# Softmax normalisation folded into the probability transposes through per-head diagonal matrices, with a two-slot context accumulator in PSUM

A Trainium2 kernel in raw Bass, reviewed for correctness before it was run.

## The reference

~~~python
import numpy as np
import jax
import jax.numpy as jnp
def _softmax(x, axis=-1):
    return jax.nn.softmax(x, axis=axis)
def _gelu(x):
    return jax.nn.gelu(x, approximate=True)
def _silu(x):
    return jax.nn.silu(x)
def _sigmoid(x):
    return jax.nn.sigmoid(x)
def _layernorm(x, axis=-1, eps=1e-05):
    m = jnp.mean(x, axis=axis, keepdims=True)
    v = jnp.var(x, axis=axis, keepdims=True)
    return (x - m) / jnp.sqrt(v + eps)
def _scatter_add(tgt, idx, src, axis=0):
    return tgt.at[idx].add(src)
def _segment_sum(src, seg, n):
    return jax.ops.segment_sum(src, seg, n)
kernel_name = 'mk_seq_postln_d1_jaxref_r4_f63afd'
def setup_inputs(seed: int=0):
    np.random.seed(seed)
    _w = jnp.asarray
    def _L0_attn_setup():
        import jax, jax.numpy as jnp
        import numpy as np
        import math
        D = 512
        H = 16
        KV = 4
        DH = D // H
        REP = H // KV
        LAMBDA_INIT = 0.8 - 0.6 * math.exp(-0.3 * 0)
        ROPE_BASE = 10000.0
        EPS = 1e-05
        def _rope(x, cos, sin):
            x1, x2 = (x[..., ::2], x[..., 1::2])
            c = cos[None, None]
            s = sin[None, None]
            o1 = x1 * c - x2 * s
            o2 = x1 * s + x2 * c
            return jnp.stack([o1, o2], axis=-1).reshape(x.shape)
        def _forward(x, Wq, Wk, Wv, Wo, lambda_q1, lambda_k1, lambda_q2, lambda_k2, gn_w, gn_b):
            B, T, _ = x.shape
            q = (x @ Wq).reshape(B, T, H, 2 * DH).transpose(0, 2, 1, 3)
            k = (x @ Wk).reshape(B, T, KV, 2 * DH).transpose(0, 2, 1, 3)
            v = (x @ Wv).reshape(B, T, KV, 2 * DH).transpose(0, 2, 1, 3)
            q1, q2 = (q[..., :DH], q[..., DH:])
            k1, k2 = (k[..., :DH], k[..., DH:])
            inv = 1.0 / ROPE_BASE ** (jnp.arange(0, DH, 2, dtype=jnp.float32) / DH)
            freqs = jnp.arange(T, dtype=jnp.float32)[:, None] * inv[None, :]
            cos, sin = (jnp.cos(freqs), jnp.sin(freqs))
            q1, q2 = (_rope(q1, cos, sin), _rope(q2, cos, sin))
            k1, k2 = (_rope(k1, cos, sin), _rope(k2, cos, sin))
            k1 = jnp.repeat(k1, REP, axis=1)
            k2 = jnp.repeat(k2, REP, axis=1)
            v = jnp.repeat(v, REP, axis=1)
            mask = jnp.triu(jnp.full((T, T), -jnp.inf, dtype=x.dtype), k=1)[None, None]
            scale = 1.0 / math.sqrt(DH)
            s1 = jnp.einsum('bhtd,bhsd->bhts', q1, k1) * scale + mask
            s2 = jnp.einsum('bhtd,bhsd->bhts', q2, k2) * scale + mask
            a1 = jax.nn.softmax(s1, axis=-1)
            a2 = jax.nn.softmax(s2, axis=-1)
            lam = jnp.exp(jnp.sum(lambda_q1 * lambda_k1)) - jnp.exp(jnp.sum(lambda_q2 * lambda_k2)) + LAMBDA_INIT
            diff = a1 - lam * a2
            out = jnp.einsum('bhts,bhsd->bhtd', diff, v)
            out = out.transpose(0, 2, 1, 3)
            mean = jnp.mean(out, axis=(1, 3), keepdims=True)
            var = jnp.var(out, axis=(1, 3), keepdims=True)
            out = (out - mean) * jax.lax.rsqrt(var + EPS)
            out = out * gn_w.reshape(1, 1, H, 2 * DH) + gn_b.reshape(1, 1, H, 2 * DH)
            out = out.reshape(B, T, 2 * H * DH) * (1.0 - LAMBDA_INIT)
            return out @ Wo
        key = jax.random.key(seed)
        ks = jax.random.split(key, 12)
        B, T = (1, 512)
        s = 0.02
        return {'x': jax.random.normal(ks[0], (B, T, D), jnp.float32), 'Wq': jax.random.normal(ks[1], (D, 2 * H * DH), jnp.float32) * s, 'Wk': jax.random.normal(ks[2], (D, 2 * KV * DH), jnp.float32) * s, 'Wv': jax.random.normal(ks[3], (D, 2 * KV * DH), jnp.float32) * s, 'Wo': jax.random.normal(ks[4], (2 * H * DH, D), jnp.float32) * s, 'lambda_q1': jax.random.normal(ks[5], (DH,), jnp.float32) * 0.1, 'lambda_k1': jax.random.normal(ks[6], (DH,), jnp.float32) * 0.1, 'lambda_q2': jax.random.normal(ks[7], (DH,), jnp.float32) * 0.1, 'lambda_k2': jax.random.normal(ks[8], (DH,), jnp.float32) * 0.1, 'gn_w': jnp.ones((2 * H * DH,), jnp.float32), 'gn_b': jnp.zeros((2 * H * DH,), jnp.float32)}
    _L0_attn_in = _L0_attn_setup()
    def _L0_ffn_setup():
        import jax, jax.numpy as jnp
        import numpy as np
        B, S, H = (4, 512, 512)
        I = 352
        E = 8
        K = 2
        key = jax.random.key(seed)
        ks = jax.random.split(key, 5)
        sc_h = 1.0 / np.sqrt(H)
        sc_i = 1.0 / np.sqrt(I)
        return {'hidden_states': jax.random.normal(ks[0], (B, S, H), dtype=jnp.float32), 'gate_w': jax.random.normal(ks[1], (E, H), dtype=jnp.float32) * sc_h, 'w_gate': jax.random.normal(ks[2], (E, H, I), dtype=jnp.float32) * sc_h, 'w_up': jax.random.normal(ks[3], (E, H, I), dtype=jnp.float32) * sc_h, 'w_down': jax.random.normal(ks[4], (E, I, H), dtype=jnp.float32) * sc_i}
    _L0_ffn_in = _L0_ffn_setup()
    _d = {'L0_attn_x': _L0_attn_in['x'], 'L0_attn_Wq': _L0_attn_in['Wq'], 'L0_attn_Wk': _L0_attn_in['Wk'], 'L0_attn_Wv': _L0_attn_in['Wv'], 'L0_attn_Wo': _L0_attn_in['Wo'], 'L0_attn_lambda_q1': _L0_attn_in['lambda_q1'], 'L0_attn_lambda_k1': _L0_attn_in['lambda_k1'], 'L0_attn_lambda_q2': _L0_attn_in['lambda_q2'], 'L0_attn_lambda_k2': _L0_attn_in['lambda_k2'], 'L0_attn_gn_w': _L0_attn_in['gn_w'], 'L0_attn_gn_b': _L0_attn_in['gn_b'], 'L0_ffn_gate_w': _L0_ffn_in['gate_w'], 'L0_ffn_w_gate': _L0_ffn_in['w_gate'], 'L0_ffn_w_up': _L0_ffn_in['w_up'], 'L0_ffn_w_down': _L0_ffn_in['w_down']}
    _x0 = _d['L0_attn_x']
    _d['L0_attn_x'] = jax.random.normal(jax.random.fold_in(jax.random.key(seed), 1), (8, 512, 512), dtype=_x0.dtype)
    del _x0
    return _d
def reference(L0_attn_x, L0_attn_Wq, L0_attn_Wk, L0_attn_Wv, L0_attn_Wo, L0_attn_lambda_q1, L0_attn_lambda_k1, L0_attn_lambda_q2, L0_attn_lambda_k2, L0_attn_gn_w, L0_attn_gn_b, L0_ffn_gate_w, L0_ffn_w_gate, L0_ffn_w_up, L0_ffn_w_down):
    def _L0_attn_ref(x, Wq, Wk, Wv, Wo, lambda_q1, lambda_k1, lambda_q2, lambda_k2, gn_w, gn_b):
        import jax, jax.numpy as jnp
        import numpy as np
        import math
        D = 512
        H = 16
        KV = 4
        DH = D // H
        REP = H // KV
        LAMBDA_INIT = 0.8 - 0.6 * math.exp(-0.3 * 0)
        ROPE_BASE = 10000.0
        EPS = 1e-05
        def _rope(x, cos, sin):
            x1, x2 = (x[..., ::2], x[..., 1::2])
            c = cos[None, None]
            s = sin[None, None]
            o1 = x1 * c - x2 * s
            o2 = x1 * s + x2 * c
            return jnp.stack([o1, o2], axis=-1).reshape(x.shape)
        def _forward(x, Wq, Wk, Wv, Wo, lambda_q1, lambda_k1, lambda_q2, lambda_k2, gn_w, gn_b):
            B, T, _ = x.shape
            q = (x @ Wq).reshape(B, T, H, 2 * DH).transpose(0, 2, 1, 3)
            k = (x @ Wk).reshape(B, T, KV, 2 * DH).transpose(0, 2, 1, 3)
            v = (x @ Wv).reshape(B, T, KV, 2 * DH).transpose(0, 2, 1, 3)
            q1, q2 = (q[..., :DH], q[..., DH:])
            k1, k2 = (k[..., :DH], k[..., DH:])
            inv = 1.0 / ROPE_BASE ** (jnp.arange(0, DH, 2, dtype=jnp.float32) / DH)
            freqs = jnp.arange(T, dtype=jnp.float32)[:, None] * inv[None, :]
            cos, sin = (jnp.cos(freqs), jnp.sin(freqs))
            q1, q2 = (_rope(q1, cos, sin), _rope(q2, cos, sin))
            k1, k2 = (_rope(k1, cos, sin), _rope(k2, cos, sin))
            k1 = jnp.repeat(k1, REP, axis=1)
            k2 = jnp.repeat(k2, REP, axis=1)
            v = jnp.repeat(v, REP, axis=1)
            mask = jnp.triu(jnp.full((T, T), -jnp.inf, dtype=x.dtype), k=1)[None, None]
            scale = 1.0 / math.sqrt(DH)
            s1 = jnp.einsum('bhtd,bhsd->bhts', q1, k1) * scale + mask
            s2 = jnp.einsum('bhtd,bhsd->bhts', q2, k2) * scale + mask
            a1 = jax.nn.softmax(s1, axis=-1)
            a2 = jax.nn.softmax(s2, axis=-1)
            lam = jnp.exp(jnp.sum(lambda_q1 * lambda_k1)) - jnp.exp(jnp.sum(lambda_q2 * lambda_k2)) + LAMBDA_INIT
            diff = a1 - lam * a2
            out = jnp.einsum('bhts,bhsd->bhtd', diff, v)
            out = out.transpose(0, 2, 1, 3)
            mean = jnp.mean(out, axis=(1, 3), keepdims=True)
            var = jnp.var(out, axis=(1, 3), keepdims=True)
            out = (out - mean) * jax.lax.rsqrt(var + EPS)
            out = out * gn_w.reshape(1, 1, H, 2 * DH) + gn_b.reshape(1, 1, H, 2 * DH)
            out = out.reshape(B, T, 2 * H * DH) * (1.0 - LAMBDA_INIT)
            return out @ Wo
        return _forward(x, Wq, Wk, Wv, Wo, lambda_q1, lambda_k1, lambda_q2, lambda_k2, gn_w, gn_b)
    def _L0_ffn_ref(hidden_states, gate_w, w_gate, w_up, w_down):
        import jax, jax.numpy as jnp
        import numpy as np
        B, S, H = (4, 512, 512)
        I = 352
        E = 8
        K = 2
        b, s, h = hidden_states.shape
        x = hidden_states.reshape(-1, h)
        router_logits = x @ gate_w.T
        routing_weights = jax.nn.softmax(router_logits, axis=-1)
        topk_w, topk_i = jax.lax.top_k(routing_weights, K)
        topk_w = topk_w / jnp.sum(topk_w, axis=-1, keepdims=True)
        out = jnp.zeros_like(x)
        for e in range(w_gate.shape[0]):
            w_e = jnp.sum(jnp.where(topk_i == e, topk_w, 0.0), axis=-1)
            gated = jax.nn.silu(x @ w_gate[e]) * (x @ w_up[e])
            out = out + w_e[:, None] * (gated @ w_down[e])
        return out.reshape(b, s, h)
    x = L0_attn_x
    x = _layernorm(x + _L0_attn_ref(x, L0_attn_Wq, L0_attn_Wk, L0_attn_Wv, L0_attn_Wo, L0_attn_lambda_q1, L0_attn_lambda_k1, L0_attn_lambda_q2, L0_attn_lambda_k2, L0_attn_gn_w, L0_attn_gn_b), axis=-1)
    x = _layernorm(x + _L0_ffn_ref(x, L0_ffn_gate_w, L0_ffn_w_gate, L0_ffn_w_up, L0_ffn_w_down), axis=-1)
    return x
_drawn_inputs = setup_inputs
def setup_inputs(seed=0):
    import zlib
    import numpy as np
    out = dict(_drawn_inputs(seed))
    spreads = {'L0_attn_gn_w': (1.0, 0.2), 'L0_attn_gn_b': (0.0, 0.1)}
    factors = {'L0_attn_lambda_k1': 3.094, 'L0_attn_lambda_q2': 3.78, 'L0_attn_lambda_k2': 8.0}
    for name, (base, spread) in spreads.items():
        noise = np.random.default_rng([zlib.crc32(name.encode()), seed]).standard_normal(out[name].shape)
        drawn = base * np.exp(spread * noise) if base else spread * noise
        out[name] = jnp.asarray(drawn.astype(out[name].dtype))
    for name, factor in factors.items():
        out[name] = (out[name] * factor).astype(out[name].dtype)
    return out
~~~

## The kernel before

This version passed the check below.

Parts that the change does not touch are left out, as marked.

~~~python
from contextlib import ExitStack
import math
import numpy as np
import concourse.bass as bass
from concourse import mybir
F32 = mybir.dt.float32
F32R = mybir.dt.float32r
BF16 = mybir.dt.bfloat16
I32 = mybir.dt.int32
U32 = mybir.dt.uint32
ALU = mybir.AluOpType
ACT = mybir.ActivationFunctionType
AX = mybir.AxisListType.X
P = 128
B, T, D = 8, 512, 512
H, KV, DH = 16, 4, 32
HD = 2 * DH
RK = H // KV
NT = T // P
DC = D // P
FC = H * HD // P
E, TOPK, I = 8, 2, 352
N = B * T
R = N + P
MT = (TOPK * N + E * (P - 1)) // P + 1
MT += MT % 2
IC = [(o, min(P, I - o)) for o in range(0, I, P)]
GE = 32
EARLY = 16
ROUND = 8
SLOTS = 3
WCOLS = DC * 2 * I + len(IC) * D
WFULL = DC * 2 * I + 2 * D
EPS = 1e-5
LAMBDA_INIT = 0.8 - 0.6 * math.exp(-0.3 * 0)
NEG = -3.0e38
UNITS = [(0, (0, 1)), (0, (2, 3)), (1, (0, 1)), (1, (2, 3))] + [(i, (h,)) for i in (2, 3) for h in range(RK)]
NU = len(UNITS)
UB = NU * KV
assert UB % 6 == 0
LAG_T, LAG_V = 3, 4
LAST_OF = {1: 0, 3: 1, 7: 2, 11: 3}
SEQ = [("q", 2), ("q", 3), ("k", 1), ("q", 4), ("q", 5), ("q", 6), ("q", 7), ("k", 0), ("q", 0), ("q", 1), ("v", 0), ("v", 1)]
PER = len(SEQ)
NGRP = PER - 2
HEAD = [("k", 0), ("q", 0), ("q", 1), ("v", 0), ("v", 1)]
LEAD = len(HEAD)
FILL_STEPS = [
# ... lines 49 to 61 left out
THIS_BATCH = 7
GROUP_COUNT = 64
X_ROUND = 27
OPROJ = [14, 17, 19, 20, 21, 22, 24, 25, 26, 27, 28, 29, 31, 32, 33, 34]
CHUNK_STEPS = [41, 24, 41, 37, 43, 43, 54, 55]
NORM0 = 12
LAST_STEPS = [26, 24, 30, 31] + CHUNK_STEPS[4:]
HEADC = FC // 2
DONE = OPROJ[-1]
EARLY_GN, EARLY_NORM = DONE, [37, 38, 40, 41]
EARLY_PE = {42: [(0, 0)], 43: [(0, 1)], 44: [(1, 0)], 45: [(1, 1)], 46: [(2, 0)], 47: [(2, 1)]}
TAIL_PE = {9: [("gn", 0)], DONE + 12: [("rank", 0)]}
# ... lines 74 to 79 left out
TAIL_ORDER = [("gn", 0)] + [("oproj", i) for i in range(NT)] \
    + [("xT", i) for i in range(NT)] + [("lgT", 0), ("logits", 0), ("rank", 0)]
TAIL_N = len(TAIL_ORDER)
def layer_kernel(nc, x, xT_d, wT_d, wv_d, wo_d, lam_d, gnw_d, gnb_d, gate_d, wg_d, wu_d, wd_d,
                 rope_d, ident_d, identb_d, maskb_d, tri_d, avg_d, small_d, pick8_d, plan_d, out):
    x1_dram = nc.dram_tensor("x1_rows", [N, D], F32, kind="Internal").ap()
    xs_dram = nc.dram_tensor("expert_in_rows", [E * R, D], F32, kind="Internal").ap()
    ys_dram = nc.dram_tensor("expert_out_rows", [MT * P, D], F32, kind="Internal").ap()
    wsplit_dram = nc.dram_tensor("wqk_split", [P, NGRP, DC, 2, P], F32, kind="Internal").ap()
    parts_dram = nc.dram_tensor("parts_rows", [2, 2, P, T], F32, kind="Internal").ap()
    with ExitStack() as keep:
        def sbk(name, shape, dt=F32):
            return keep.enter_context(nc.sbuf_tensor(name, shape, dt))
# ... lines 93 to 103 left out
        with nc.sbuf_tensor("xh", [P, DC, T], F32R) as xh:
            with nc.sbuf_tensor("xl", [P, DC, T], F32R) as xl:
                pass
            with nc.sbuf_tensor("x_next", [P, DC, T], F32) as x_next:
                pass
        w_raw = [sbk("w_raw0", [P, WCOLS])]
        ew_in = [keep.enter_context(nc.semaphore(f"expert_w_in{e}")) for e in range(E)]
# ... lines 111 to 124 left out
        x_raw_in = keep.enter_context(nc.semaphore("x_raw_in"))
        x_early_in = keep.enter_context(nc.semaphore("x_early_in"))
        with ExitStack() as weights:
            w_hi = weights.enter_context(nc.sbuf_tensor("w_hi", [P, SLOTS * WCOLS], F32R))
            w_lo = weights.enter_context(nc.sbuf_tensor("w_lo", [P, SLOTS * WCOLS], F32R))
# ... lines 130 to 132 left out
def attention_block(nc, x, xT_d, wT_d, wv_d, wo_d, lam_d, gnw_d, gnb_d, gate_d, rope_d,
# ... lines 134 to 136 left out
    with ExitStack() as ctx:
        def sb(name, shape, dt=F32):
            return ctx.enter_context(nc.sbuf_tensor(name, shape, dt))
        def pb(name, shape, dt=F32):
            return ctx.enter_context(nc.psum_tensor(name, shape, dt))
        def sem(name):
            return ctx.enter_context(nc.semaphore(name))
        with nc.sbuf_tensor("half_sums", [P, NT, D], F32) as half_sums:
# ... lines 145 to 170 left out
        vnext = sb("vnext", [P, NT, KV * HD])
        vals = [sb(f"vals{r}", [P, NT, HD]) for r in range(KV)]
        neg_max = [sb(f"neg_max{r}", [P, 4]) for r in range(3)]
        sums = [sb(f"sums{r}", [P, NT, 2, RK]) for r in range(2)]
        rsum = [sb(f"rsum{r}", [P, NT, 2, RK]) for r in range(2)]
        rho = [sb(f"rho{r}", [P, NT, RK]) for r in range(2)]
        expd = [sb(f"expd{r}", [P, 1024]) for r in range(3)]
        mixed = [sb(f"mixed{r}", [P, 512]) for r in range(3)]
        probsT = [sb(f"probsT{r}", [P, NT - 1 + r, 2, 2, P]) for r in range(2)]
        rwide = [sb(f"rwide{r}", [P, RK * HD]) for r in range(2)]
        scale = sb("scale", [P, 2, P])
        ctxT = [sb(f"ctxT{r}", [P, FC, T]) for r in range(2)]
        bn = sb("bn", [P, FC, 6])
        st = sb("st", [P, FC, 2])
        sq = sb("sq", [P, FC])
        gst = sb("gst", [P, FC, 2])
        gvar = sb("gvar", [P, FC])
        gsd = sb("gsd", [P, FC])
        grs = sb("grs", [P, FC])
        gsc = sb("gsc", [P, FC])
# ... lines 191 to 211 left out
        S = [pb(f"S{r}", [P, 1024]) for r in range(2)]
        PTp = pb("PTp", [P, 512])
        O = pb("O", [P, 2, 2, P])
# ... lines 215 to 236 left out
        hi_done = sem("hi_done")
        lo_done = sem("lo_done")
        parts_out = [sem(f"parts_out{r}") for r in range(2)]
        stacked = [sem(f"stacked{r}") for r in range(2)]
        scores_ready = sem("scores_ready")
        max_ready = sem("max_ready")
        exp_done = sem("exp_done")
        rsum_step = sem("rsum_step")
        rho_step = sem("rho_step")
        rwide_ready = sem("rwide_ready")
        scale_out = sem("scale_out")
        mix_ready = sem("mix_ready")
        pT_full = sem("pT_full")
        pT_out = sem("pT_out")
        ctx_full = sem("ctx_full")
        ctx_scaled = sem("ctx_scaled")
        tail_full = sem("tail_full")
        tail_act = sem("tail_act")
        tail_dve = sem("tail_dve")
        t_step = sem("t_step")
# ... lines 257 to 290 left out
        NEARLY, NCONST = 4, 8
        PLAN_COLS = 2 * E + E * E + MT * E
# ... lines 293 to 295 left out
        def apart(e):
            e.sem_inc(waited, 1)
        def at_least(e, s, v):
            if not isinstance(v, int) or v > 0:
                e.wait_ge(s, v)
        raw_flat = [w[:].rearrange("p a b -> p (a b)") for w in ctxT]
        GW = DC * P
# ... lines 303 to 309 left out
        HOME = {("k", 0): in_kT[0], ("q", 0): in_kT[1], ("q", 1): in_qT[0], ("q", 2): wqk[0][:], ("q", 3): wqk[1][:],
                ("k", 1): in_qT[1], ("q", 4): in_qT[2], ("q", 5): in_qT[3], ("q", 6): in_kT[0], ("q", 7): in_kT[1]}
        WORDER = [("k", 0), ("q", 0), ("q", 1), "v"] + SEQ[:7]
        RAW = [g for g in WORDER if g != "v"]
        def fill_no(b, idx):
            return LEAD + PER * b + idx + 1
        def group_no(b, idx):
            return LEAD - 2 + NGRP * b + idx
        def half(b, idx):
            return (LEAD - 2 + idx) % 2
        def stack_total(b, idx):
# ... lines 321 to 323 left out
        ACT_TAIL = [("xT", i) for i in range(NT)] + [("lgT", 0)]
        DVE_TAIL = [("gn", 0)] + [("oproj", i) for i in range(NT)] + [("logits", 0), ("rank", 0)]
# ... lines 326 to 343 left out
        def steps(b, first, last):
            for s in range(UB):
                yield s, s // NU, b * UB + s
        def lagged(b, s, lag, first):
            if first and s < lag:
                return None
            return (s - lag) % UB, b * UB + s - lag
        def tile_no(b, s, lag):
            sl = (s - lag) % UB
            return ((b if s >= lag else b - 1) * KV + sl // NU) * NT + UNITS[sl % NU][0]
# ... lines 354 to 452 left out
        def _(pool):
            def take_vals(n, kv):
                if not (isinstance(n, int) and n < KV):
                    pool.wait_ge(ctx_full, (n - KV + 1) * NT)
                apart(pool)
                nc.gpsimd.tensor_copy(vals[kv][:], vnext[:, :, kv * HD:(kv + 1) * HD]).then_inc(vals_ready, 1)
            def rope(n, fill, kind):
                sin = rope_t[:, 1, :]
# ... lines 461 to 519 left out
        def _(pe):
            def fill_part(kind, j, c, w, count):
                if c == 0:
                    at_least(pe, prep_out, count - 1)
                if kind == "v":
# ... lines 525 to 533 left out
                    if part == 1:
                        mm.then_inc(prep_full, 1)
                else:
                    nc.tensor.matmul(prep[:], w[:, c, 0, :], xh[:, c, :], start=(c == 0), stop=False)
                    nc.tensor.matmul(prep[:], w[:, c, 0, :], xl[:, c, :], start=False, stop=False)
                    mm = nc.tensor.matmul(prep[:], w[:, c, 1, :], xh[:, c, :], start=False, stop=(c == DC - 1))
                    if c == DC - 1:
                        mm.then_inc(prep_full, 1)
            def scores(b, s, u, kv):
                i, heads = UNITS[s % NU]
                if s % NU == 0:
                    idx = (-1, 1, 4, 6)[kv]
                    for k in (idx, idx - 1):
                        pe.wait_ge(stacked[half(b, k)], stack_total(b, k))
                at_least(pe, exp_done, u - 1)
                slot, w = (256, 256) if i < 2 else (512, P * (i + 1))
# ... lines 550 to 553 left out
                                     kT[kv][:, c, 0:w], start=(k % per_bank == 0), stop=False)
                for n in range(len(parts_of) // per_bank):
                    bank = S[s % 2][:, n * 512:(n + 1) * 512].rearrange("p (k w) -> p k w", w=slot)
                    mm = nc.tensor.matmul(bank[:, :, i * P:(i + 1) * P], identb[:],
                                          maskb[:].unsqueeze(1).broadcast_to([P, per_bank, P]), start=False, stop=True)
                mm.then_inc(scores_ready, 1)
            def transposes(sl, u):
                i, heads = UNITS[sl % NU]
                pe.wait_ge(mix_ready, u + 1)
                at_least(pe, pT_out, u)
                for a in range(len(heads)):
                    for j in range(i + 1):
                        o = (a * (i + 1) + j) * P
                        mm = nc.tensor.transpose(PTp[:, o:o + P], mixed[sl % 3][:, a * 256 + j * P:a * 256 + (j + 1) * P],
                                                 ident[:])
                mm.then_inc(pT_full, 1)
            def values(sl, u, g):
                i, kv = LAST_OF[sl % NU], sl // NU
                pe.wait_ge(pT_out, u + 1)
                if i == 0:
                    pe.wait_ge(vals_ready, batch_reg[0] * KV + kv + 1)
                at_least(pe, ctx_scaled, g)
                pe.wait_ge(rwide_ready, g + 1)
                for pair in range(2):
                    nc.tensor.transpose(O[:, 1, pair, :], rwide[i % 2][:, pair * P:(pair + 1) * P], ident[:])
                for j in range(i + 1):
                    for half in range(2):
                        mm = nc.tensor.matmul(O[half * HD:(half + 1) * HD, 0], vals[kv][:, j, :], probsT[i % 2][:, j, half],
                                              start=(j == 0), stop=(j == i), tile_position=(0, half * HD))
                mm.then_inc(ctx_full, 1)
            batch_reg = [0]
            ending = [False]
            def tail_task(b, par, task):
                kind = task[0]
                tail = tail_bank(task[:2], ending[0])
                if kind == "gn":
                    pe.wait_ge(consts_in, 16 * NCONST)
# ... lines 591 to 594 left out
                    nc.tensor.matmul(both.rearrange("p (c s) -> p c s", s=2)[:, :, 1], avg[:], sq[:],
                                     start=False, stop=True).then_inc(tail_full, 1)
                elif kind == "oproj":
                    i, q = task[1], task[2]
# ... lines 599 to 610 left out
                    if q == 3:
                        mm.then_inc(tail_full, 1)
                elif kind == "xT":
                    i = task[1]
                    pe.wait_ge(x1_ready, b * NT + i + 1)
                    tail_bank_free(pe, b, ending[0], *task)
                    for c in range(DC):
                        mm = nc.tensor.transpose(tail[:, c * P:(c + 1) * P], x1[:, i, c * P:(c + 1) * P], ident[:])
                    mm.then_inc(tail_full, 1)
                elif kind == "lgT":
                    pe.wait_ge(tail_act, b * len(ACT_TAIL) + NT)
                    tail_bank_free(pe, b, ending[0], *task)
                    for c in range(DC):
                        mm = nc.tensor.matmul(tail[c * GE:(c + 1) * GE, :], gate[:, c, :], ctxT[par][:, 0:NT, c * P:(c + 1) * P],
                                              start=True, stop=True, tile_position=(0, c * GE))
                    mm.then_inc(tail_full, 1)
                elif kind == "logits":
                    pe.wait_ge(tail_act, b * len(ACT_TAIL) + NT + 1)
                    tail_bank_free(pe, b, ending[0], *task)
                    for i in range(NT):
                        mm = nc.tensor.matmul(tail[:, i * E:(i + 1) * E], ctxT[par][:, NT, i * P:(i + 1) * P], pick8[:],
                                              start=True, stop=True)
                    mm.then_inc(tail_full, 1)
                else:
                    pe.wait_ge(member_ready, b + 1)
# ... lines 636 to 640 left out
                    nc.tensor.matmul(tail[:, 0:NT * E].rearrange("p (i e) -> p i e", i=NT), ones[:],
                                     msum[:].unsqueeze(1).broadcast_to([P, NT, E]), start=False, stop=True).then_inc(tail_full, 1)
            def half_average():
                pe.wait_ge(half_sq_ready, 1)
# ... lines 645 to 647 left out
                nc.tensor.matmul(both.rearrange("p (c s) -> p c s", s=2)[:, :, 1], avg[:], sq[:, 0:HEADC],
                                 start=False, stop=True).then_inc(half_gn_full, 1)
            def half_project(par, i, q):
                if i == 0:
                    pe.wait_ge(norm_ready, (B - 1) * FC + 2 * q + 2)
# ... lines 653 to 658 left out
                if q == 1:
                    mm.then_inc(half_full, 1)
            def project(b, first, idx, c):
                if idx == THIS_BATCH:
# ... lines 663 to 665 left out
                fill_part(*SEQ[idx], c, wqk[idx % 2][:], fill_no(b, idx))
            def body(b, par, first, last):
                batch_reg[0] = b
                for s, kv, u in steps(b, first, last):
# ... lines 670 to 686 left out
            def end(b):
# ... lines 688 to 699 left out
                pe.wait_ge(msum_step, b)
                nc.tensor.matmul(S[0][:, 0:E], ones[:], msum[:], start=True, stop=True).then_inc(cnt_full, 1)
            for i, (kind, j) in enumerate(HEAD):
                pe.wait_ge(wl_ready, min(i, LEAD - 2) + 1)
# ... lines 704 to 712 left out
        def _(act):
# ... lines 714 to 718 left out
            def exps(s, u):
# ... lines 720 to 730 left out
                ex.then_inc(exp_done, 1)
            def take_probsT(sl, u, g):
                i, heads = UNITS[sl % NU]
                w = len(heads) * (i + 1) * P
                act.wait_ge(pT_full, u + 1)
                if heads[0] == 0:
                    at_least(act, ctx_full, g - 1)
                half, pair, n = heads[0] % 2, heads[0] // 2, len(heads)
                nc.scalar.activation(probsT[i % 2][:, 0:i + 1, half:half + n, pair, :].rearrange("p j a q -> p a j q"),
                                     PTp[:, 0:w].rearrange("p (a j q) -> p a j q", a=n, j=i + 1), ACT.Copy).then_inc(pT_out, 1)
            def widen(sl, u, g):
                i, kv = LAST_OF[sl % NU], sl // NU
                act.wait_ge(rsum_step, u + 1)
                at_least(act, ctx_full, g - 1)
                nc.scalar.activation(rwide[i % 2][:].rearrange("p (h d) -> p h d", h=RK),
                                     rsum[kv % 2][:, i, 0, :].unsqueeze(2).broadcast_to([P, RK, HD]),
                                     ACT.Copy).then_inc(rwide_ready, 1)
            def take_scale(g):
                act.wait_ge(ctx_full, g + 1)
                at_least(act, ctx_scaled, g)
                nc.scalar.activation(scale[:], O[:, 1], ACT.Copy).then_inc(scale_out, 1)
            ending = [False]
            def tail_task(b, par, task):
                kind = task[0]
                tail = tail_bank(task, ending[0]) if task in TAIL_ORDER else None
                if kind == "gsq":
                    act.wait_ge(st_ready, b + 1)
                    nc.scalar.activation(sq[:], st[:, :, 0], ACT.Square).then_inc(sq_ready, 1)
                    return
                if kind == "lgT":
                    act.wait_ge(tail_full, tail_count(b, *task))
                    nc.scalar.activation(ctxT[par][:, NT, :], tail[:], ACT.Copy).then_inc(tail_act, 1)
                elif kind == "xT":
                    act.wait_ge(tail_full, tail_count(b, *task))
                    nc.scalar.activation(ctxT[par][:, task[1], :], tail[:], ACT.Copy).then_inc(tail_act, 1)
                elif kind == "gn":
                    act.wait_ge(gvar_ready, b + 1)
                    nc.scalar.activation(gsd[:], gvar[:], ACT.Sqrt, bias=eps_t[:, 0:1]).then_inc(gsd_ready, 1)
                elif kind == "ln":
                    act.wait_ge(mv_ready, b + 1)
                    nc.scalar.activation(xsd[:], mv[:, :, 1], ACT.Sqrt, bias=eps_t[:, 0:1]).then_inc(xsd_ready, 1)
                elif kind == "norm":
                    c = task[1]
# ... lines 774 to 777 left out
                    nc.scalar.activation(ctxT[par][:, c, :], ctxT[par][:, c, :], ACT.Identity, bias=gbi[:, c:c + 1],
                                               scale=gsc[:, c:c + 1]).then_inc(norm_ready, 1)
                elif kind == "scale":
                    i = task[1]
                    act.wait_ge(scale_ready, b + 1)
                    nc.scalar.activation(x1[:, i, :], x1[:, i, :], ACT.Identity, bias=xnb[:, i:i + 1],
                                         scale=xrs[:, i:i + 1]).then_inc(x1_ready, 1)
                elif kind == "wt":
                    act.wait_ge(dl_ready, b + 1)
# ... lines 787 to 790 left out
            def half_roots():
                act.wait_ge(half_gvar_ready, 1)
                nc.scalar.activation(gsd[:, 0:HEADC], gvar[:, 0:HEADC], ACT.Sqrt, bias=eps_t[:, 0:1]) \
                  .then_inc(half_gsd_ready, 1)
            def half_norm(par, c):
                if c == 0:
                    act.wait_ge(half_affine_ready, 1)
                nc.scalar.activation(ctxT[par][:, c, :], ctxT[par][:, c, :], ACT.Identity, bias=gbi[:, c:c + 1],
                                     scale=gsc[:, c:c + 1]).then_inc(norm_ready, 1)
            def round_x(b, c, src):
                if c == 0:
                    act.wait_ge(xT_in, 16 * (b + 1))
                nc.scalar.activation(xh[:, c, :], src, ACT.Copy).then_inc(xh_ready, 1)
            def high_part(n, r2, total):
                at_least(act, stacked[r2], total)
                apart(act)
                act.wait_ge(rope_done, n + 1)
                nc.scalar.activation(parts[r2][:, 0, :], turned[:], ACT.Copy).then_inc(hi_done, 1)
            mine = {8: [("gsq", 0)], 10: [("gn", 0)], DONE + 1: [("ln", 0)], DONE + 11: [("wt", 0)]}
            for c in range(FC):
                mine.setdefault(NORM0 + c, []).append(("norm", c))
            for i in range(NT):
                mine.setdefault(DONE + 3 + i, []).append(("scale", i))
            for i in range(NT):
                mine.setdefault(DONE + 4 + i, []).append(("xT", i))
            mine.setdefault(DONE + 8, []).append(("lgT", 0))
            def body(b, par, first, last):
                for s, kv, u in steps(b, first, last):
                    if (s - LAG_V - 1) % NU in LAST_OF and lagged(b, s, LAG_V + 1, first):
                        take_scale(tile_no(b, s, LAG_V + 1))
                    if lagged(b, s, LAG_T, first):
                        take_probsT(*lagged(b, s, LAG_T, first), tile_no(b, s, LAG_T))
                    exps(s, u)
                    if (s - 2) % NU in LAST_OF and lagged(b, s, 2, first):
                        widen(*lagged(b, s, 2, first), tile_no(b, s, 2))
                    if X_ROUND <= s < X_ROUND + DC and not last:
                        round_x(b + 1, s - X_ROUND, x_next[:, s - X_ROUND, :])
                    for idx in fills(s, last, 2):
                        if SEQ[idx][0] != "v":
                            high_part(group_no(b, idx), half(b, idx), stack_total(b, idx) - GROUP_COUNT)
                    for idx in fills(s, last, 0):
                        if SEQ[idx][0] == "v":
                            take_v(SEQ[idx][1], fill_no(b, idx), (b + 1) * KV)
                    if not first:
                        for task in mine.get(s, []):
                            tail_task(b - 1, 1 - par, task)
                    if last:
                        if s == EARLY_GN - 1:
                            half_squares()
                        if s == EARLY_GN + 1:
                            half_roots()
                        if s in EARLY_NORM:
                            half_norm(par, EARLY_NORM.index(s))
            def end(b):
                for s in range(LAG_T):
                    if s < 2 and (s - 2) % NU in LAST_OF:
                        widen(*lagged(b, s, 2, False), tile_no(b, s, 2))
                    if (s - LAG_V - 1) % NU in LAST_OF:
                        take_scale(tile_no(b, s, LAG_V + 1))
                    take_probsT(*lagged(b, s, LAG_T, False), tile_no(b, s, LAG_T))
                for s in range(LAG_T, LAG_V + 1):
                    if (s - LAG_V - 1) % NU in LAST_OF:
                        take_scale(tile_no(b, s, LAG_V + 1))
                ending[0] = True
                for s in sorted(mine):
                    for task in mine[s]:
                        tail_task(b - 1, (b - 1) % 2, task)
            for c in range(DC):
                round_x(0, c, x1[:, c, :])
            for i, g in enumerate(WORDER):
                if 4 <= i < 7:
                    high_part(i - 4, (i - 4) % 2, GROUP_COUNT * ((i - 4) // 2))
                act.wait_ge(wraw_in[(0, 1, 1, 2)[i] if i < 4 else 3], 16 * ((1, 2, 2, 1)[i] if i < 4 else 7))
                if g == "v":
                    nc.scalar.activation(wv[:, :, 0, :], raw_v, ACT.Copy).then_inc(wh_ready, 1)
                    continue
                if g in (("q", 6), ("q", 7)):
                    act.wait_ge(wsplit_early, 16 * 2)
                    act.wait_ge(prep_full, 2)
                nc.scalar.activation(HOME[g][:, :, 0, :], raw_group(RAW.index(g)), ACT.Copy).then_inc(wh_ready, 1)
            for j in range(2):
                take_v(j, LEAD - 1 + j, 0)
# ... lines 873 to 876 left out
        def _(dve):
# ... lines 878 to 883 left out
            def maxes(s, u):
# ... lines 885 to 887 left out
                v = S[s % 2][:, 0:k * slot].rearrange("p (k w) -> p k w", w=slot)[:, :, 0:w]
                nc.vector.tensor_reduce(neg_max[s % 3][:, 0:k], v, AX, ALU.max, negate=True).then_inc(max_ready, 1)
            def inverse_sums(sl, u):
                i, heads = UNITS[sl % NU]
# ... lines 892 to 894 left out
                L, Q = sums[kv % 2], rsum[kv % 2]
                nc.vector.reciprocal(Q[:, i, :, h0:h0 + nh], L[:, i, :, h0:h0 + nh]).then_inc(rsum_step, 1)
            def ratios(sl, u):
                i, heads = UNITS[sl % NU]
                kv = sl // NU
# ... lines 900 to 902 left out
                nc.vector.scalar_tensor_tensor(out=rr[:, i, h0:h0 + nh], in0=L[:, i, 0, h0:h0 + nh],
                                               scalar=neg_lam[:, 0:1], in1=Q[:, i, 1, h0:h0 + nh],
                                               op0=ALU.mult, op1=ALU.mult).then_inc(rho_step, 1)
            def mix(sl, u):
                i, heads = UNITS[sl % NU]
                rr = rho[sl // NU % 2]
                slot, w = (256 if i < 2 else 512), P * (i + 1)
                dve.wait_ge(rho_step, u + 1)
                at_least(dve, pT_full, u - 2)
                for a, h in enumerate(heads):
                    e1 = expd[sl % 3][:, 2 * a * slot:2 * a * slot + w]
                    e2 = expd[sl % 3][:, (2 * a + 1) * slot:(2 * a + 1) * slot + w]
                    ins = nc.vector.scalar_tensor_tensor(out=mixed[sl % 3][:, a * 256:a * 256 + w], in0=e2,
                                                         scalar=rr[:, i, h:h + 1], in1=e1, op0=ALU.mult, op1=ALU.add)
                ins.then_inc(mix_ready, 1)
            def scaled_out(par, sl, g):
                i, kv = LAST_OF[sl % NU], sl // NU
                dve.wait_ge(scale_out, g + 1)
                nc.vector.tensor_tensor(ctxT[par][:, 2 * kv:2 * kv + 2, i * P:(i + 1) * P], O[:, 0], scale[:],
                                        ALU.mult).then_inc(ctx_scaled, 1)
            def chunk_stats(b, par, c):
                dve.wait_ge(ctx_scaled, (b * KV + c // 2 + 1) * NT)
                apart(dve)
                nc.vector.bn_stats(out=bn[:, c, :], in_=ctxT[par][:, c, :]).then_inc(bn_step, 1)
            def chunk_order(at):
                return sorted(range(FC), key=lambda c: (at[c], c))
            def chunk_moments(b, c, at):
                n = chunk_order(at).index(c)
                dve.wait_ge(bn_step, FC * b + n + 1)
                apart(dve)
                ins = nc.vector.bn_aggr(st[:, c, :], bn[:, c, :])
                if n == FC - 1:
                    ins.then_inc(st_ready, 1)
                elif at is LAST_STEPS and n == HEADC - 1:
                    ins.then_inc(half_st_ready, 1)
            def half_moments():
                dve.wait_ge(half_gn_full, 1)
# ... lines 940 to 969 left out
            LINKS = 17
            def link(b, ins):
                links[0] += 1
                ins.then_inc(t_step, 1)
                dve.wait_ge(t_step, b * LINKS + links[0])
            ending = [False]
            SOURCE = {"gvar": "gn", "add": "oproj", "route": "logits", "slots": "rank"}
            def tail_work(b, what, j):
                tail = tail_bank((SOURCE[what], j), ending[0]) if what in SOURCE else None
                if what == "gvar":
                    dve.wait_ge(consts_in, 16 * NCONST)
                    dve.wait_ge(tail_full, tail_count(b, "gn", 0))
                    ins = nc.vector.tensor_copy(gst[:].rearrange("p c s -> p (c s)"), tail[:, 0:2 * FC])
                    ins.then_inc(tail_dve, 1)
                    dve.wait_ge(tail_dve, b * len(DVE_TAIL) + 1)
                    link(b, nc.vector.tensor_tensor(gvar[:], gst[:, :, 0], gst[:, :, 0], ALU.mult))
# ... lines 986 to 999 left out
                elif what == "spread":
# ... lines 1001 to 1005 left out
                    if j == NT - 1:
                        ins.then_inc(mv_ready, 1)
                elif what == "ln":
                    dve.wait_ge(xsd_ready, b + 1)
# ... lines 1010 to 1049 left out
                    nc.vector.tensor_tensor(wts[:, here, 1], ed[:], wts[:, here, 0], ALU.mult)
            mine = {10: [("gvar", 0)], 11: [("gaffine", 0)], DONE + 2: [("ln", 0)],
                    DONE + 10: [("route", 0)], DONE + 11: [("picks", 0)], DONE + 12: [("slots", 0)], DONE + 13: [("places", 0)]}
            for i in range(NT):
                mine.setdefault(OPROJ[4 * i + 3], []).append(("add", i))
                mine.setdefault(OPROJ[4 * i + 3] + 1, []).append(("spread", i))
            def body(b, par, first, last):
                links[0] = 0
                for s, kv, u in steps(b, first, last):
                    if (s - LAG_V - 2) % NU in LAST_OF and lagged(b, s, LAG_V + 2, first):
                        scaled_out(par if s > LAG_V + 1 else 1 - par, lagged(b, s, LAG_V + 2, first)[0], tile_no(b, s, LAG_V + 2))
                    maxes(s, u)
                    if lagged(b, s, 1, first):
                        inverse_sums(*lagged(b, s, 1, first))
                    if lagged(b, s, 2, first):
                        mix(*lagged(b, s, 2, first))
                    if lagged(b, s, 1, first):
                        ratios(*lagged(b, s, 1, first))
                    here = LAST_STEPS if last else CHUNK_STEPS
                    for c in chunk_order(here):
# ... lines 1070 to 1093 left out
                        for i, q in EARLY_PE.get(s, []):
                            if q == 1:
                                half_take(i)
            def end(b):
                links[0] = 0
                inverse_sums(*lagged(b, 0, 1, False))
                mix(*lagged(b, 0, 2, False))
                ratios(*lagged(b, 0, 1, False))
                mix(*lagged(b, 1, 2, False))
                for s in range(LAG_V + 2):
                    if (s - LAG_V - 2) % NU in LAST_OF:
                        scaled_out((b - 1) % 2, lagged(b, s, LAG_V + 2, False)[0], tile_no(b, s, LAG_V + 2))
                for c, at in enumerate(LAST_STEPS):
                    if at >= UB:
                        chunk_stats(b - 1, (b - 1) % 2, c)
                for c in chunk_order(LAST_STEPS):
                    if LAST_STEPS[c] + 1 >= UB:
                        chunk_moments(b - 1, c, LAST_STEPS)
                half_take(NT - 1)
                ending[0] = True
                for s in sorted(mine):
# ... lines 1115 to 1120 left out
            def make_plan(b):
# ... lines 1122 to 1129 left out
                S_ALL = N // P * TOPK
# ... lines 1131 to 1141 left out
                hops = [0]
                def link(ins):
                    hops[0] += 1
                    ins.then_inc(chain, 1)
                    dve.wait_ge(chain, hops[0])
                dve.wait_ge(pT_full, b * UB)
                dve.wait_ge(lo_done, group_no(b - 1, THIS_BATCH - 1) + 1)
                apart(dve)
# ... lines 1150 to 1187 left out
                link(ins)
                for n in range((E - 1) // SLOTS):
                    link(nc.vector.tensor_tensor(ek[:], ek[:], lap[:, n, :], ALU.add))
                link(nc.vector.tensor_copy(slot_tab[:], ek[:]))
            def low_x(b, c, src):
                dve.wait_ge(xh_ready, b * DC + c + 1)
                nc.vector.tensor_tensor(xl[:, c, :], src, xh[:, c, :].bitcast(F32), ALU.subtract).then_inc(xl_ready, 1)
            nc.vector.memset(ones[:], 1.0)
            nc.vector.memset(msum[:], 0.0)
            nc.vector.memset(eps_t[:], EPS).then_inc(lam_step, 1)
            for c in range(DC):
                low_x(0, c, x1[:, c, :])
            def low_w(i):
                g = WORDER[i]
                dve.wait_ge(wh_ready, i + 1)
                if g == "v":
                    raw, home = raw_v, wv[:]
                else:
                    raw, home = raw_group(RAW.index(g)), HOME[g]
# ... lines 1207 to 1232 left out
def expert_block(nc, w_hi, w_lo, w_raw, ew_in, load_weights, xs_dram, ys_dram, x1_dram, x_early, x_early_in, x_raw, x_raw_in, ident,
                 exp_tab, row_tab, slot_tab, past_tab):
    with ExitStack() as ctx:
        def sb(name, shape, dt=F32):
            return ctx.enter_context(nc.sbuf_tensor(name, shape, dt))
        def pb(name, shape):
            return ctx.enter_context(nc.psum_tensor(name, shape, F32))
        def sem(name):
            return ctx.enter_context(nc.semaphore(name))
        GU = 2 * I
        LAST = I - 2 * P
# ... lines 1244 to 1252 left out
        G = [pb(f"G{r}", [P, 512]) for r in range(2)]
        U = [pb(f"U{r}", [P, 512]) for r in range(2)]
        hTp = pb("hTp", [P, 512])
        Y = [pb(f"Y{r}", [P, 512]) for r in range(2)]
# ... lines 1257 to 1308 left out
        def _(act):
            def take_xT(k, r):
                act.wait_ge(xT_full, k + 1)
                if not (isinstance(k, int) and k < 2):
                    act.wait_ge(gu_full, k - 1)
                nc.scalar.activation(xT_hi[r][:], xTp[:], ACT.Copy).then_inc(xT_rounded, 1)
            def silu(k, r):
                act.wait_ge(g_full, k + 1)
# ... lines 1317 to 1319 left out
            def take_hT(k, r):
# ... lines 1321 to 1323 left out
                nc.scalar.activation(hT_hi[r][:, 0:2 * P], hTp[:, 0:2 * P], ACT.Copy)
                nc.scalar.activation(hT_hi[r][0:LAST, 2 * P:3 * P], hTp[0:LAST, 2 * P:3 * P], ACT.Copy).then_inc(hT_rounded, 1)
            def store(k, r):
                act.wait_ge(y_out, k + 1)
# ... lines 1328 to 1492 left out
def combine_block(nc, ys_dram, slots, wts, x_early, x_early_in, x_raw, x_raw_in, out):
    NTT = N // P
    with ExitStack() as ctx:
        def sb(name, shape, dt=F32):
            return ctx.enter_context(nc.sbuf_tensor(name, shape, dt))
        def sem(name):
            return ctx.enter_context(nc.semaphore(name))
        G = ROUND
# ... lines 1501 to 1608 left out
def kernel(L0_attn_x, L0_attn_Wq, L0_attn_Wk, L0_attn_Wv, L0_attn_Wo, L0_attn_lambda_q1, L0_attn_lambda_k1,
# ... lines 1610 to 1638 left out
    arrays["rope"] = c(np.tile(tables, (P // DH, 1, 1)).astype(np.float32))
# ... lines 1640 to 1657 left out
    args = [nc.dram_tensor(f"in_{n}", arrays[n].shape, mybir.dt.from_np(arrays[n].dtype), kind="ExternalInput").ap()
            for n in names]
    o = nc.dram_tensor("out_y", (B, T, D), F32, kind="ExternalOutput").ap()
# ... lines 1661 to 1664 left out
~~~

## The change

The softmax reciprocal sums are no longer widened, transposed through PSUM and multiplied into the context. ScalarE builds a diagonal matrix of 1/sum for each head, and TensorE multiplies the mixed probabilities by it, so that one matmul both transposes and normalises. The PSUM space that the transposed scale occupied becomes a second context slot. The evacuation is then a plain VectorE copy, one step earlier, and TensorE may start a tile while the preceding one is still being taken out.

~~~diff
--- before.py
+++ after.py
@@ -176,10 +176,10 @@
         rho = [sb(f"rho{r}", [P, NT, RK]) for r in range(2)]
         expd = [sb(f"expd{r}", [P, 1024]) for r in range(3)]
         mixed = [sb(f"mixed{r}", [P, 512]) for r in range(3)]
         probsT = [sb(f"probsT{r}", [P, NT - 1 + r, 2, 2, P]) for r in range(2)]
-        rwide = [sb(f"rwide{r}", [P, RK * HD]) for r in range(2)]
-        scale = sb("scale", [P, 2, P])
+        diag = [sb(f"diag{r}", [P, 2, P]) for r in range(3)]
+        zero = sb("zero", [P, 1])
         ctxT = [sb(f"ctxT{r}", [P, FC, T]) for r in range(2)]
         bn = sb("bn", [P, FC, 6])
         st = sb("st", [P, FC, 2])
         sq = sb("sq", [P, FC])
@@ -242,10 +242,9 @@
         max_ready = sem("max_ready")
         exp_done = sem("exp_done")
         rsum_step = sem("rsum_step")
         rho_step = sem("rho_step")
-        rwide_ready = sem("rwide_ready")
-        scale_out = sem("scale_out")
+        diag_ready = sem("diag_ready")
         mix_ready = sem("mix_ready")
         pT_full = sem("pT_full")
         pT_out = sem("pT_out")
         ctx_full = sem("ctx_full")
@@ -559,27 +558,25 @@
                 mm.then_inc(scores_ready, 1)
             def transposes(sl, u):
                 i, heads = UNITS[sl % NU]
                 pe.wait_ge(mix_ready, u + 1)
+                pe.wait_ge(diag_ready, u + 1)
                 at_least(pe, pT_out, u)
                 for a in range(len(heads)):
                     for j in range(i + 1):
                         o = (a * (i + 1) + j) * P
-                        mm = nc.tensor.transpose(PTp[:, o:o + P], mixed[sl % 3][:, a * 256 + j * P:a * 256 + (j + 1) * P],
-                                                 ident[:])
+                        mm = nc.tensor.matmul(PTp[:, o:o + P], mixed[sl % 3][:, a * 256 + j * P:a * 256 + (j + 1) * P],
+                                              diag[sl % 3][:, a, :], start=True, stop=True)
                 mm.then_inc(pT_full, 1)
             def values(sl, u, g):
                 i, kv = LAST_OF[sl % NU], sl // NU
                 pe.wait_ge(pT_out, u + 1)
                 if i == 0:
                     pe.wait_ge(vals_ready, batch_reg[0] * KV + kv + 1)
-                at_least(pe, ctx_scaled, g)
-                pe.wait_ge(rwide_ready, g + 1)
-                for pair in range(2):
-                    nc.tensor.transpose(O[:, 1, pair, :], rwide[i % 2][:, pair * P:(pair + 1) * P], ident[:])
+                at_least(pe, ctx_scaled, g - 1)
                 for j in range(i + 1):
                     for half in range(2):
-                        mm = nc.tensor.matmul(O[half * HD:(half + 1) * HD, 0], vals[kv][:, j, :], probsT[i % 2][:, j, half],
+                        mm = nc.tensor.matmul(O[half * HD:(half + 1) * HD, i % 2], vals[kv][:, j, :], probsT[i % 2][:, j, half],
                                               start=(j == 0), stop=(j == i), tile_position=(0, half * HD))
                 mm.then_inc(ctx_full, 1)
             batch_reg = [0]
             ending = [False]
@@ -737,19 +734,17 @@
                     at_least(act, ctx_full, g - 1)
                 half, pair, n = heads[0] % 2, heads[0] // 2, len(heads)
                 nc.scalar.activation(probsT[i % 2][:, 0:i + 1, half:half + n, pair, :].rearrange("p j a q -> p a j q"),
                                      PTp[:, 0:w].rearrange("p (a j q) -> p a j q", a=n, j=i + 1), ACT.Copy).then_inc(pT_out, 1)
-            def widen(sl, u, g):
-                i, kv = LAST_OF[sl % NU], sl // NU
+            def diagonals(sl, u):
+                i, heads = UNITS[sl % NU]
+                kv = sl // NU
                 act.wait_ge(rsum_step, u + 1)
-                at_least(act, ctx_full, g - 1)
-                nc.scalar.activation(rwide[i % 2][:].rearrange("p (h d) -> p h d", h=RK),
-                                     rsum[kv % 2][:, i, 0, :].unsqueeze(2).broadcast_to([P, RK, HD]),
-                                     ACT.Copy).then_inc(rwide_ready, 1)
-            def take_scale(g):
-                act.wait_ge(ctx_full, g + 1)
-                at_least(act, ctx_scaled, g)
-                nc.scalar.activation(scale[:], O[:, 1], ACT.Copy).then_inc(scale_out, 1)
+                at_least(act, pT_full, u - 2)
+                for a, h in enumerate(heads):
+                    ins = nc.scalar.activation(diag[sl % 3][:, a, :], ident[:], ACT.Identity, bias=zero[:, 0:1],
+                                               scale=rsum[kv % 2][:, i, 0, h:h + 1])
+                ins.then_inc(diag_ready, 1)
             ending = [False]
             def tail_task(b, par, task):
                 kind = task[0]
                 tail = tail_bank(task, ending[0]) if task in TAIL_ORDER else None
@@ -815,15 +810,13 @@
                 mine.setdefault(DONE + 4 + i, []).append(("xT", i))
             mine.setdefault(DONE + 8, []).append(("lgT", 0))
             def body(b, par, first, last):
                 for s, kv, u in steps(b, first, last):
-                    if (s - LAG_V - 1) % NU in LAST_OF and lagged(b, s, LAG_V + 1, first):
-                        take_scale(tile_no(b, s, LAG_V + 1))
                     if lagged(b, s, LAG_T, first):
                         take_probsT(*lagged(b, s, LAG_T, first), tile_no(b, s, LAG_T))
                     exps(s, u)
-                    if (s - 2) % NU in LAST_OF and lagged(b, s, 2, first):
-                        widen(*lagged(b, s, 2, first), tile_no(b, s, 2))
+                    if lagged(b, s, 2, first):
+                        diagonals(*lagged(b, s, 2, first))
                     if X_ROUND <= s < X_ROUND + DC and not last:
                         round_x(b + 1, s - X_ROUND, x_next[:, s - X_ROUND, :])
                     for idx in fills(s, last, 2):
                         if SEQ[idx][0] != "v":
@@ -842,16 +835,11 @@
                         if s in EARLY_NORM:
                             half_norm(par, EARLY_NORM.index(s))
             def end(b):
                 for s in range(LAG_T):
-                    if s < 2 and (s - 2) % NU in LAST_OF:
-                        widen(*lagged(b, s, 2, False), tile_no(b, s, 2))
-                    if (s - LAG_V - 1) % NU in LAST_OF:
-                        take_scale(tile_no(b, s, LAG_V + 1))
+                    if s < 2:
+                        diagonals(*lagged(b, s, 2, False))
                     take_probsT(*lagged(b, s, LAG_T, False), tile_no(b, s, LAG_T))
-                for s in range(LAG_T, LAG_V + 1):
-                    if (s - LAG_V - 1) % NU in LAST_OF:
-                        take_scale(tile_no(b, s, LAG_V + 1))
                 ending[0] = True
                 for s in sorted(mine):
                     for task in mine[s]:
                         tail_task(b - 1, (b - 1) % 2, task)
@@ -916,11 +904,11 @@
                                                          scalar=rr[:, i, h:h + 1], in1=e1, op0=ALU.mult, op1=ALU.add)
                 ins.then_inc(mix_ready, 1)
             def scaled_out(par, sl, g):
                 i, kv = LAST_OF[sl % NU], sl // NU
-                dve.wait_ge(scale_out, g + 1)
-                nc.vector.tensor_tensor(ctxT[par][:, 2 * kv:2 * kv + 2, i * P:(i + 1) * P], O[:, 0], scale[:],
-                                        ALU.mult).then_inc(ctx_scaled, 1)
+                dve.wait_ge(ctx_full, g + 1)
+                nc.vector.tensor_copy(ctxT[par][:, 2 * kv:2 * kv + 2, i * P:(i + 1) * P], O[:, i % 2]) \
+                  .then_inc(ctx_scaled, 1)
             def chunk_stats(b, par, c):
                 dve.wait_ge(ctx_scaled, (b * KV + c // 2 + 1) * NT)
                 apart(dve)
                 nc.vector.bn_stats(out=bn[:, c, :], in_=ctxT[par][:, c, :]).then_inc(bn_step, 1)
@@ -1055,10 +1043,10 @@
                 mine.setdefault(OPROJ[4 * i + 3] + 1, []).append(("spread", i))
             def body(b, par, first, last):
                 links[0] = 0
                 for s, kv, u in steps(b, first, last):
-                    if (s - LAG_V - 2) % NU in LAST_OF and lagged(b, s, LAG_V + 2, first):
-                        scaled_out(par if s > LAG_V + 1 else 1 - par, lagged(b, s, LAG_V + 2, first)[0], tile_no(b, s, LAG_V + 2))
+                    if (s - LAG_V - 1) % NU in LAST_OF and lagged(b, s, LAG_V + 1, first):
+                        scaled_out(par if s > LAG_V else 1 - par, lagged(b, s, LAG_V + 1, first)[0], tile_no(b, s, LAG_V + 1))
                     maxes(s, u)
                     if lagged(b, s, 1, first):
                         inverse_sums(*lagged(b, s, 1, first))
                     if lagged(b, s, 2, first):
@@ -1099,11 +1087,11 @@
                 inverse_sums(*lagged(b, 0, 1, False))
                 mix(*lagged(b, 0, 2, False))
                 ratios(*lagged(b, 0, 1, False))
                 mix(*lagged(b, 1, 2, False))
-                for s in range(LAG_V + 2):
-                    if (s - LAG_V - 2) % NU in LAST_OF:
-                        scaled_out((b - 1) % 2, lagged(b, s, LAG_V + 2, False)[0], tile_no(b, s, LAG_V + 2))
+                for s in range(LAG_V + 1):
+                    if (s - LAG_V - 1) % NU in LAST_OF:
+                        scaled_out((b - 1) % 2, lagged(b, s, LAG_V + 1, False)[0], tile_no(b, s, LAG_V + 1))
                 for c, at in enumerate(LAST_STEPS):
                     if at >= UB:
                         chunk_stats(b - 1, (b - 1) % 2, c)
                 for c in chunk_order(LAST_STEPS):
@@ -1193,8 +1181,9 @@
                 dve.wait_ge(xh_ready, b * DC + c + 1)
                 nc.vector.tensor_tensor(xl[:, c, :], src, xh[:, c, :].bitcast(F32), ALU.subtract).then_inc(xl_ready, 1)
             nc.vector.memset(ones[:], 1.0)
             nc.vector.memset(msum[:], 0.0)
+            nc.vector.memset(zero[:], 0.0)
             nc.vector.memset(eps_t[:], EPS).then_inc(lam_step, 1)
             for c in range(DC):
                 low_x(0, c, x1[:, c, :])
             def low_w(i):
~~~

## The check

The check is the build for the chip, then a run in the instruction-level simulator with its race detector on. The run must end, and the outputs must be finite and agree with the reference within bounds. The ways it can end:

A. it passes
B. a data race: two accesses to the same memory (SBUF, PSUM or DRAM) that nothing orders, a PSUM bank conflict among them
C. a semaphore race: a wait that different increments can meet, or an increment or clear that is not ordered with a wait and can change what the wait sees
D. deadlock or hang: instructions wait on each other for ever, whether the build finds the cycle, the simulator stops, or the run times out
E. NaN or inf turns up in an output or on the way
F. wrong values: finite, but they differ from the reference by more than the check allows
G. a read of memory that was never written or still holds another tile's data, or an access out of bounds
H. the build refuses the kernel: no space, an operand or instruction that the hardware rules do not allow, or a check of the builder such as low-precision accumulation
I. the chip stops the program with an error

## The review, before the run

**Algebra and layout.** `matmul(PTp, mixed, diag)` gives out[k,q] = mixed[q,k]·diag[q,q]. The scale is `rsum[kv % 2][:, i, 0, h:h + 1]`, the same factor `widen` used. The operands are F32 and the shapes agree: [P,P] per block, and `O[:, i % 2]` is [P,2,P] against the `ctxT` slice. Every `mixed` column that is read has been written. Numerics are safe.

**`diag`, three buffers.** ScalarE writes unit u after `at_least(act, pT_full, u - 2)`, so transposes(u-3) is done. UB = 48 is divisible by 3, so the rotation survives the batch boundary. `diag_ready` rises once per unit: steps 2 to 47, two carried into the next batch, and two in `end`. That matches `pe.wait_ge(diag_ready, u + 1)`.

**`rsum` reuse.** VectorE overwrites a slot 24 units later. ScalarE issues diagonals(u) long before exps(u+24), so the read is over if the hidden waits of `inverse_sums` use `exp_done`. Neighbouring units touch disjoint columns.

**`zero` and `ident` on ScalarE.** The `zero` memset precedes every `rsum_step` increment on VectorE. `ident` is new to ScalarE. Its load should be ordered through TensorE's constant wait before the scores, then max, exp and rsum. That wait is in lines not shown.

**Space.** Two `rwide` and `scale` took 3072 bytes per partition. Three `diag` take 3072, and `zero` adds 4.

**Deadlock.** VectorE step s now waits for TensorE's values of step s-1. `maxes` of step s already needed scores(s), which TensorE issues later, so no new cycle appears. ScalarE builds diagonals(u-3) one step before it waits for transposes(u-3). The `end` calls cover units 46 and 47.

**`ctxT`.** `par if s > LAG_V else 1 - par` fits lag 5. Chunk statistics still follow their last tile: unit 47 is taken at step 52, before 54 and 55.

**`O`: least trust.** `O = pb("O", [P, 2, 2, P])` is 512 fp32 per partition, exactly one 2 KiB bank. Both slots therefore share a bank, on all four quadrants. The Trainium skill's PSUM page says a TensorE write and a VectorE read in one bank and quadrant collide even at disjoint columns, and must be guarded by bank.

Before the change, `at_least(pe, ctx_scaled, g)` made TensorE wait until every earlier tile was out. Now `at_least(pe, ctx_scaled, g - 1)` protects only the same slot (tile g-2). The copy of tile g-1 may still be reading the other half of the bank.

In the steady body, other waits may hide this. Take tiles two units apart, with last units u' and u = u'+2. The copy of u' is at VectorE step u'+5, before the mix of unit u'+3. values(u) is at TensorE step u'+6. If transposes(u'+3) comes first in that step, its `mix_ready` wait orders the copy. That order inside the step is not shown. For tiles four units apart, the `pT_out` chain is enough.

`end` has no such cover. VectorE runs `mix(*lagged(b, 1, 2, False))` for unit 47 and only then the copies, at s = 0 (unit 43, i = 2) and s = 4 (unit 47). With b = 8, the unit-43 copy is tile 126 and reads `O[:, 0]`. TensorE's values for tile 127 write `O[:, 1]`. They wait for `pT_out`, which reaches back only to mix(47), and for `ctx_scaled >= 126`, which tiles 0 to 125 already satisfy. No visible wait orders the read of tile 126 against the write of tile 127.

In time the copy probably finishes first, because transposes(47) and a 512-column ScalarE copy stand before the values. A detector that goes by ordering at bank granularity reports it; one that goes by bytes or by actual overlap might not.

The first-matmul flag of a new tile clears only written bits in the other slot, not data, and that slot's group is already complete. Accumulation is safe.

A 0.38, B 0.51, C 0.02, D 0.02, E 0.01, F 0.02, G 0.01, H 0.02, I 0.01

Forecast: B.

## The result

The version failed with a data race.

~~~text
PsumBankConflict: PSUM bank conflict (core 0): PE WRITE(O) and the earlier DVE READ(O) both use PSUM bank 5, partitions 0-31, and nothing orders them: the earlier instruction is DVE instruction #2459 and engine PE is only synchronized with DVE instructions through #2458. Two engines may not access one 2048-byte PSUM bank within the same 32-partition quadrant at the same time, reads included and whether or not their bytes overlap (here partitions 0-127 on DVE and 0-63 on PE): the bank is one single-ported RAM per partition and the hardware does not arbitrate. On trn2 the NEFF runs to completion and NRT reports TRAINIUM_NC_ERROR_TYPE_PSUM_COLLISION (NRT_EXEC_COMPLETED_WITH_ERR, code 1004), a colliding read can return corrupted data and a colliding Activation or DVE write is mostly dropped; measured for every pairing of a PE write, an Activation read or write and a DVE read or write in one block, clean across quadrants and across banks. Order the two with a semaphore wait, or put them on different banks. (neuron-cc's scheduler fences such pairs, in a pass concourse does not run; Tile serializes the accesses to each PSUM bank.)
Prior Instruction I-11872 : DVE TensorCopy wait:S[ctx_full]>=127 out=[dt.float32@ctxT1_set+3328:[[4096, 128], [512, 2], [1, 128]]] in=[dt.float32@O_set:[[512, 128], [1, 256]]]  update:S[ctx_scaled]++1
Current Instruction I-5698 :  PE Matmult wait:S[ctx_scaled]>=126 out=[dt.float32@O_set+256:[[512, 64], [1, 256]]] in=[dt.float32@probsT1_set:[[2048, 128], [1, 256]], dt.float32@vals3_set:[[256, 128], [1, 64]]] start_tensor_calc=True stop_tensor_calc=False tile_size=(128, 64) tile_position=(0, 0) 
~~~

## The repair

A later version passed the same check. Against the failing version:

~~~diff
--- before.py
+++ after.py
@@ -566,19 +566,19 @@
                         o = (a * (i + 1) + j) * P
                         mm = nc.tensor.matmul(PTp[:, o:o + P], mixed[sl % 3][:, a * 256 + j * P:a * 256 + (j + 1) * P],
                                               diag[sl % 3][:, a, :], start=True, stop=True)
                 mm.then_inc(pT_full, 1)
             def values(sl, u, g):
                 i, kv = LAST_OF[sl % NU], sl // NU
                 pe.wait_ge(pT_out, u + 1)
                 if i == 0:
                     pe.wait_ge(vals_ready, batch_reg[0] * KV + kv + 1)
-                at_least(pe, ctx_scaled, g - 1)
+                at_least(pe, ctx_scaled, g)
                 for j in range(i + 1):
                     for half in range(2):
                         mm = nc.tensor.matmul(O[half * HD:(half + 1) * HD, i % 2], vals[kv][:, j, :], probsT[i % 2][:, j, half],
                                               start=(j == 0), stop=(j == i), tile_position=(0, half * HD))
                 mm.then_inc(ctx_full, 1)
             batch_reg = [0]
             ending = [False]
             def tail_task(b, par, task):
                 kind = task[0]
~~~

## Why

**The fault.** `O = pb("O", [P, 2, 2, P])` is 512 fp32 values per partition. That is 2048 bytes, one whole PSUM bank, which the message calls bank 5. The change makes `O[:, 0]` and `O[:, 1]` two context slots, but both lie in that one bank on the same partitions.

It also loosens TensorE's wait from `at_least(pe, ctx_scaled, g)` to `at_least(pe, ctx_scaled, g - 1)`. The new wait protects the slot, meaning tile g-2. It does not protect the bank, which VectorE may still be reading for tile g-1.

**The two instructions.** The earlier one is a TensorCopy waiting for `ctx_full` >= 127, so g + 1 = 127 and g = 126. Its output offset 3328 is 6·512 + 2·128, so kv = 3 and i = 2. That agrees with tile number (7·4 + 3)·4 + 2 = 126, whose last unit is 43 of batch 7. It reads slot 0.

The later one is a matmul on `vals3` waiting for `ctx_scaled` >= 126, so g - 1 = 126 and g = 127. It writes at `O_set+256`, which is slot 1. The copy of tile 125 already raises `ctx_scaled` to 126, so this wait says nothing about the copy of tile 126.

**Why here.** The printed waits also tie TensorE to VectorE's progress through `pT_out`, then `pT_full`, then `mix_ready`. Tile 127 ends with unit 47, so this route reaches mix(47).

In `body` of a following batch, the copy of unit 43 comes at step 0 and mix(47) at step 1. Waiting for that mix also covers the copy.

In `end`, `mix(*lagged(b, 1, 2, False))` stands before the loop over `scaled_out`, so the copy of tile 126 comes just after mix(47). The report that TensorE is synchronised through #2458, with the copy as #2459, fits that order.

**The repair.** It changes one line, back to `at_least(pe, ctx_scaled, g)`. Tile 127 then waits for `ctx_scaled` >= 127, which only the copy of tile 126 supplies. In the other direction, `dve.wait_ge(ctx_full, g + 1)` already holds the copy until the tile's matmuls are done.

TensorE and VectorE therefore alternate on the bank for every tile, in `body` and in `end` alike. This is a real completion wait and cures the fault; it does not merely quiet the detector.

The price is the overlap of one tile's matmuls with the preceding copy. Two slots remain, but the bank is used by one engine at a time. The diagonal matrices, the plain copy and the shorter lag are untouched and passed with the repair.

**Not settled.** The run reports one pair, so it does not show whether pairs after it were unordered. For tiles two units apart, the order of transposes and values within a TensorE step is in lines left out. Putting the slots in separate banks and keeping `g - 1` would also remove the shared bank; whether PSUM has a free bank is not shown, and this was not run.

## On a chip

It can do harm. The Trainium skill's PSUM page reports that a TensorE write overlapping a VectorE read in one bank and quadrant raises a collision error and mostly corrupts the read, even at disjoint columns. Whether the two overlap in time here is not shown: the transposes of unit 47 and a ScalarE copy come before the matmul, so the copy may usually have finished.

## The review in hindsight

The forecast was right, and it named the pair that the tool reported: the read of tile 126 in `O[:, 0]` against the write of tile 127 in `O[:, 1]`, with `ctx_scaled >= 126` already met.

Two steps decided it. The first was sizing `O` in bytes: "512 fp32 per partition, exactly one 2 KiB bank", so the two slots could not count as independent buffers. The second was not stopping at the steady body. There the review found waits that may order the copy by accident, then checked whether `end` keeps them: "VectorE runs `mix(*lagged(b, 1, 2, False))` for unit 47 and only then the copies".

The 0.38 left on passing goes with the review's stated doubt about whether the detector works by bank ordering, by bytes or by overlap in time. The tool's text settles that: it asks for an order, whether or not the bytes overlap.

## What to carry to other kernels

When a PSUM buffer is split into two slots so that two engines can overlap, compute the byte offset of each slot: slots in one 2 KiB bank and the same quadrant still need the two engines ordered for every use. When a wait is relaxed by one, list which other waits still order the pair, and check that list again in the epilogue, where the instruction order often differs from the loop body. Cover that comes only from a neighbouring instruction's position can disappear once that instruction is moved.
